# A change to a kernel

A Trainium2 kernel in Tile for eight cores. Each change is traced through the code before it is run; then its result is given, and at the end why.

## The inputs

From the reference program:

~~~python
kernel_name = 'mk_seq_postln_d1_jaxref_r8_731139'
~~~

The reference program's inputs, by name, type and shape, before any split over the cores:

~~~text
L0_attn_inputs_embeds: bfloat16 [8, 256, 128]
L0_attn_Wqkv: bfloat16 [12, 384, 128]
L0_attn_bqkv: bfloat16 [12, 384]
L0_attn_Wproj: bfloat16 [12, 128, 128]
L0_attn_bproj: bfloat16 [12, 128]
L0_ffn_q_w: bfloat16 [128, 128]
L0_ffn_k_w: bfloat16 [128, 128]
L0_ffn_v_w: bfloat16 [128, 128]
L0_ffn_out_w: bfloat16 [128, 128]
L0_ffn_gate_w: bfloat16 [128, 128]
L0_ffn_gate_b: bfloat16 [128]
L0_ffn_scale_w: bfloat16 [16, 8]
L0_ffn_n1_g: bfloat16 [128]
L0_ffn_n1_b: bfloat16 [128]
L0_ffn_n2_g: bfloat16 [128]
L0_ffn_n2_b: bfloat16 [128]
L0_ffn_moe_gate_w: bfloat16 [128, 8]
L0_ffn_moe_gate_b: bfloat16 [8]
L0_ffn_w1: bfloat16 [8, 128, 256]
L0_ffn_b1: bfloat16 [8, 256]
L0_ffn_ln_g: bfloat16 [8, 256]
L0_ffn_ln_b: bfloat16 [8, 256]
L0_ffn_w2: bfloat16 [8, 256, 128]
L0_ffn_b2: bfloat16 [8, 128]
L0_ffn_res_scale: bfloat16 [8]
~~~

## The kernel

This version passes the check below.

~~~python
import ml_dtypes
import numpy as np
from concourse import mybir
BF = mybir.dt.bfloat16
F32 = mybir.dt.float32
U32 = mybir.dt.uint32
ALU = mybir.AluOpType
ACT = mybir.ActivationFunctionType
AX = mybir.AxisListType
NL = 12
NE = 7
SC = 8.0 ** -0.5
EPS = 1e-5
ENG = {mybir.EngineType.PE, mybir.EngineType.DVE, mybir.EngineType.Activation}
C_ID, C_ID2, C_BLK, C_TRI, C_IOTA, C_CM = 0, 128, 256, 384, 400, 416
CW = C_CM + 512
def input_shard_spec():
    return {"L0_attn_inputs_embeds": (("core_a", "core_b", "hbm"), None, None)}
def kernel(tc, ins, outs):
    nc = tc.nc
    V, S, G, T, SP = nc.vector, nc.scalar, nc.gpsimd, nc.tensor, nc.sync
    def I(n):
        a = ins["L0_" + n]
        return a[(slice(None),) * len(a.shape)]
    x_in = I("attn_inputs_embeds")
    out = outs[0]
    with tc.sbuf_pool(name="const", bufs=1) as cp, tc.sbuf_pool(name="work", bufs=2) as wk:
        def ct(shape, dt, name):
            return cp.tile(shape, dt, name=name)
        bf = ml_dtypes.bfloat16
        cst = np.zeros((128, CW), dtype=bf)
        p = np.arange(128)
        eye = np.eye(128)
        cst[:, C_ID:C_ID + 128] = eye
        cst[:, C_ID2:C_ID2 + 128] = 2 * eye
        blk_np = (p[:, None] // 8 == p[None, :] // 8).astype(np.float32)
        cst[:, C_BLK:C_BLK + 128] = blk_np
        cst[:, C_TRI:C_TRI + NL] = p[:, None] <= np.arange(NL)[None, :]
        cst[:, C_IOTA:C_IOTA + 8] = np.arange(8)[None, :]
        for j in range(4):
            cst[:, C_CM + 128 * j:C_CM + 128 * (j + 1)] = ((p // 8) % 4 == j)[None, :]
        cst_d = nc.inline_tensor(cst, name="cst_tab")
        K = ct([128, CW], BF, "K")
        xT0 = ct([128, 256], BF, "xT0")
        WqkvT = [ct([128, 384], BF, f"WqkvT{l}") for l in range(NL)]
        WpT = ct([128, NL, 128], BF, "WpT")
        Wp = ct([128, NL, 128], BF, "Wp")
        bq = ct([128, 384], BF, "bq")
        bp = ct([128, 128], BF, "bp")
        V.memset(bq[:], 0.0)
        V.memset(bp[:], 0.0)
        wq_src = I("attn_Wqkv")
        wp_src = I("attn_Wproj")
        SP.dma_start_transpose(out=xT0[:].unsqueeze(1), in_=x_in[0])
        S.dma_start(out=K[:, 0:C_CM], in_=cst_d[:, 0:C_CM])
        S.dma_start(out=bq[:NL], in_=I("attn_bqkv"))
        S.dma_start(out=bp[:NL], in_=I("attn_bproj"))
        SP.dma_start_transpose(out=WqkvT[0][:].unsqueeze(1), in_=wq_src[0])
        SP.dma_start(out=Wp[:, 0:2], in_=wp_src[0:2].rearrange("l a b -> a l b"))
        SP.dma_start_transpose(out=WqkvT[1][:].unsqueeze(1), in_=wq_src[1])
        SP.dma_start_transpose(out=WpT[:, 0:2].rearrange("p l c -> p (l c)").unsqueeze(1), in_=wp_src[0:2].rearrange("l a b -> (l a) b"))
        SP.dma_start_transpose(out=WqkvT[2][:].unsqueeze(1), in_=wq_src[2])
        SP.dma_start_transpose(out=WqkvT[3][:].unsqueeze(1), in_=wq_src[3])
        SP.dma_start(out=Wp[:, 2:6], in_=wp_src[2:6].rearrange("l a b -> a l b"))
        SP.dma_start_transpose(out=WpT[:, 2:6].rearrange("p l c -> p (l c)").unsqueeze(1), in_=wp_src[2:6].rearrange("l a b -> (l a) b"))
        for l in range(4, 7):
            SP.dma_start_transpose(out=WqkvT[l][:].unsqueeze(1), in_=wq_src[l])
        SP.dma_start(out=Wp[:, 6:12], in_=wp_src[6:12].rearrange("l a b -> a l b"))
        SP.dma_start_transpose(out=WpT[:, 6:12].rearrange("p l c -> p (l c)").unsqueeze(1), in_=wp_src[6:12].rearrange("l a b -> (l a) b"))
        for l in range(7, 12):
            SP.dma_start_transpose(out=WqkvT[l][:].unsqueeze(1), in_=wq_src[l])
        qw = ct([128, 128], BF, "qw"); kw = ct([128, 128], BF, "kw"); vw = ct([128, 128], BF, "vw")
        ow = ct([128, 128], BF, "ow"); gw = ct([128, 128], BF, "gw")
        for t, n in ((qw, "q_w"), (kw, "k_w"), (vw, "v_w"), (ow, "out_w"), (gw, "gate_w")):
            G.dma_start(out=t[:], in_=I("ffn_" + n))
        scol = ct([128, 1], BF, "scol")
        G.dma_start(out=scol[:], in_=I("ffn_scale_w").rearrange("h (d o) -> (h d) o", o=1))
        gbcol = ct([128, 1], BF, "gbcol")
        G.dma_start(out=gbcol[:], in_=I("ffn_gate_b").rearrange("(d o) -> d o", o=1))
        G.dma_start(out=K[:, C_CM:CW], in_=cst_d[:, C_CM:CW])
        lnr = ct([128, 4, 128], BF, "lnr")
        for i, n in enumerate(("n1_g", "n1_b", "n2_g", "n2_b")):
            SP.dma_start(out=lnr[:, i], in_=I("ffn_" + n).partition_broadcast(128))
        mgw = ct([128, 8], BF, "mgw")
        SP.dma_start(out=mgw[:], in_=I("ffn_moe_gate_w"))
        mgb = ct([128, 8], BF, "mgb")
        SP.dma_start(out=mgb[:], in_=I("ffn_moe_gate_b").partition_broadcast(128))
        W1 = ct([128, NE, 256], BF, "W1")
        SP.dma_start(out=W1[:], in_=I("ffn_w1")[1:8].rearrange("e c f -> c e f"))
        W2 = ct([128, NE, 2, 128], BF, "W2")
        for fc in range(2):
            SP.dma_start(out=W2[:, :, fc], in_=I("ffn_w2")[1:8, fc * 128:(fc + 1) * 128].rearrange("e p d -> p e d"))
        tab = ct([128, 3, 256], BF, "tab")
        tab2 = ct([128, 129], BF, "tab2")
        G.memset(tab[:], 0.0)
        G.memset(tab2[:], 0.0)
        for i, n in enumerate(("b1", "ln_g", "ln_b")):
            SP.dma_start(out=tab[:8, i], in_=I("ffn_" + n))
        SP.dma_start(out=tab2[:8, 0:128], in_=I("ffn_b2"))
        SP.dma_start(out=tab2[:8, 128:129], in_=I("ffn_res_scale").rearrange("(e o) -> e o", o=1))
        ident = K[:, C_ID:C_ID + 128]
        id2 = K[:, C_ID2:C_ID2 + 128]
        blk = K[:, C_BLK:C_BLK + 128]
        tri = K[:, C_TRI:C_TRI + NL]
        iota = K[:, C_IOTA:C_IOTA + 8]
        ones = ct([128, 128], BF, "ones")
        V.memset(ones[:], 1.0)
        epsc = ct([128, 1], F32, "epsc")
        V.memset(epsc[:], EPS)
        warm = ct([128, 1], F32, "warm")
        S.activation(warm[:], epsc[:], ACT.Sqrt)
        mask = ct([128, 128], F32, "mask")
        V.tensor_scalar(mask[:], blk, SC, None, op0=ALU.mult)
        va = ct([128, 2, 16, 9], BF, "va")
        G.memset(va[:, :, :, 8:9], 1.0)
        mq = [ct([128, 2, 128], BF, f"mq{j}") for j in range(4)]
        for j in range(4):
            G.memset(mq[j][:], 0.0)
        oh = ct([128, 2, 128], BF, "oh")
        G.memset(oh[:], 0.0)
        def ln_stats(chunks, name):
            st = wk.tile([128, 2, 6], F32, name="st_" + name)
            mv = wk.tile([128, 2, 2], F32, name="mv_" + name)
            sd = wk.tile([128, 2], F32, name="sd_" + name)
            r = wk.tile([128, 2], F32, name="rs_" + name)
            for i in range(2):
                V.bn_stats(st[:, i], chunks[i])
            for i in range(2):
                V.bn_aggr(mv[:, i], st[:, i])
            S.activation(sd[:], mv[:, :, 1], ACT.Sqrt, bias=epsc[:, 0:1])
            V.reciprocal(r[:], sd[:])
            return mv, r
        h = ct([128, 2, 128], BF, "h")
        qcol = ct([128, NL], F32, "qcol")
        cbp = ct([128, NL], F32, "cbp")
        BDq = ct([128, 128], BF, "BDq")
        kwm = ct([128, 4, 128], BF, "kwm")
        with tc.psum_pool(name="pl", bufs=1) as pp:
            def pt(shape, tag, dt=F32, bufs=1):
                return pp.tile(shape, dt, name=tag, tag=tag, bufs=bufs)
            xv = xT0[:].rearrange("c (p j) -> c j p", j=2)
            with tc.manual_schedule(engines=ENG):
                XZ = pt([128, 512], "XZ")
                Xa = XZ[:, 0:256]
                Za = XZ[:, 256:512].rearrange("p (j c) -> p j c", j=2)
                def mmx(o, lhsT, rhs, start):
                    T.matmul(o, lhsT=lhsT, rhs=rhs, start=start, stop=True, skip_group_check=True)
                def kv_bias(l):
                    ps = [pt([128, 256], f"pkv{j}") for j in range(2)]
                    for j in range(2):
                        mmx(ps[j][:], K[:, C_ID + l:C_ID + l + 1].to_broadcast([128, 128]), bq[:, 128:384], True)
                    return ps
                def kv_x(ps, xs, l):
                    for j in range(2):
                        mmx(ps[j][:], xs[j], WqkvT[l][:, 128:384], False)
                def kv_evac(ps):
                    KV = [wk.tile([128, 256], BF, name=f"KV{j}", tag=f"KV{j}", bufs=2) for j in range(2)]
                    V.tensor_copy(KV[0][:], ps[0][:])
                    S.copy(KV[1][:], ps[1][:])
                    return KV
                def mk_P(l):
                    pP = pt([128, 384], "P")
                    mmx(pP[:], Wp[:, l], WqkvT[l + 1][:], True)
                    return pP
                pq = pt([128, 256], "pq")
                pkv = kv_bias(0)
                kv_x(pkv, [xv[:, 0], xv[:, 1]], 0)
                KV = kv_evac(pkv)
                mmx(pq[:], WqkvT[0][:, 0:128], xv, True)
                c0 = pt([128, 384], "P")
                mmx(c0[:, 0:NL], bq[:, 0:128], K[:, C_ID:C_ID + NL], True)
                mmx(c0[:, NL:2 * NL], bp[:], tri, True)
                S.copy(qcol[:], c0[:, 0:NL])
                S.copy(cbp[:], c0[:, NL:2 * NL])
                qT = wk.tile([128, 256], BF, name="qT", tag="qT", bufs=2)
                S.activation(qT[:], pq[:], ACT.Identity, bias=qcol[:, 0:1])
                mmx(Xa, ident, xv, True)
                xh = wk.tile([128, 256], BF, name="xh", tag="xh", bufs=2)
                pP = mk_P(0)
                for l in range(NL):
                    last = l == NL - 1
                    pM = pt([128, 128], "pM")
                    T.matmul(pM[:], lhsT=KV[0][:, 0:128], rhs=KV[0][:, 128:256], start=True, stop=False)
                    T.matmul(pM[:], lhsT=KV[1][:, 0:128], rhs=KV[1][:, 128:256], start=False, stop=True)
                    if l == 0:
                        for j in range(2):
                            mmx(Za[:, j], xv[:, j], id2, False)
                            mmx(Za[:, j], ones[:], bp[:], False)
                        S.activation(xh[:], Xa, ACT.Identity, bias=cbp[:, 0:1])
                    if not last:
                        P = wk.tile([128, 384], BF, name="P", tag="Ps", bufs=2)
                        V.tensor_copy(P[:], pP[:])
                        npkv = kv_bias(l + 1)
                        if l + 1 < NL - 1:
                            pP = mk_P(l + 1)
                    M = wk.tile([128, 128], BF, name="M", tag="M", bufs=2)
                    V.tensor_tensor(M[:], pM[:], mask[:], op=ALU.mult)
                    y = [wk.tile([128, 128], BF, name=f"y{j}", tag=f"y{j}", bufs=2) for j in range(2)]
                    for j in range(2):
                        py = pt([128, 128], f"py{j}")
                        mmx(py[:], M[:], qT[:, j * 128:(j + 1) * 128], True)
                        (V.tensor_copy if j == 0 else S.copy)(y[j][:], py[:])
                    if not last:
                        kv_x(npkv, [xh[:, 0:128], xh[:, 128:256]], l + 1)
                        npq = pt([128, 256], "pq")
                        mmx(npq[:], WqkvT[l + 1][:, 0:128], xh[:], True)
                        for j in range(2):
                            mmx(npkv[j][:], y[j][:], P[:, 128:384], False)
                        KV = kv_evac(npkv)
                        for j in range(2):
                            mmx(npq[:, j * 128:(j + 1) * 128], P[:, 0:128], y[j][:], False)
                        qT = wk.tile([128, 256], BF, name="qT", tag="qT", bufs=2)
                        S.activation(qT[:], npq[:], ACT.Identity, bias=qcol[:, l + 1:l + 2])
                        if l < NL - 2:
                            for j in range(2):
                                mmx(Xa[:, j * 128:(j + 1) * 128], WpT[:, l], y[j][:], False)
                    for j in range(2):
                        mmx(Za[:, j], y[j][:], WpT[:, l], False)
                    if l < NL - 2:
                        xh = wk.tile([128, 256], BF, name="xh", tag="xh", bufs=2)
                        S.activation(xh[:], Xa, ACT.Identity, bias=cbp[:, l + 1:l + 2])
                    if l == 8:
                        BD = ct([128, 128], BF, "BD")
                        sc32 = ct([128, 1], F32, "sc32")
                        G.tensor_copy(sc32[:], scol[:])
                        gbh = ct([128, 1], F32, "gbh")
                        G.tensor_scalar(gbh[:], gbcol[:], 0.5, None, op0=ALU.mult)
                        V.tensor_scalar(BD[:], blk, sc32[:, 0:1], None, op0=ALU.mult)
                        G.tensor_tensor(kwm[:], kw[:].unsqueeze(1).to_broadcast([128, 4, 128]),
                                        K[:, C_CM:CW].rearrange("p (j d) -> p j d", j=4), op=ALU.mult)
                    if l == 10:
                        pqt = pt([128, 128], "P", dt=BF)
                        T.transpose(pqt[:], qw[:], ident)
                        qwT = ct([128, 128], BF, "qwT")
                        S.copy(qwT[:], pqt[:])
                        pbd = pt([128, 128], "P")
                        mmx(pbd[:], qwT[:], BD[:], True)
                        S.copy(BDq[:], pbd[:])
            mv, r = ln_stats([Za[:, 0], Za[:, 1]], "l1")
            nmr = wk.tile([128, 1], F32, name="nmr")
            V.scalar_tensor_tensor(nmr[:], mv[:, 1, 0:1], -1.0, r[:, 1:2], op0=ALU.mult, op1=ALU.mult)
            V.tensor_scalar(h[:, 0], Za[:, 0], mv[:, 0, 0:1], r[:, 0:1], op0=ALU.subtract, op1=ALU.mult)
            S.activation(h[:, 1], Za[:, 1], ACT.Identity, scale=r[:, 1:2], bias=nmr[:, 0:1])
        hT = ct([128, 256], BF, "hT")
        km = ct([128, 4, 256], BF, "km")
        qs = ct([128, 256], BF, "qs")
        hb = ct([128, 2, 128], F32, "hb")
        x1 = ct([128, 2, 128], BF, "x1")
        x2 = ct([128, 2, 128], F32, "x2")
        with tc.psum_pool(name="pa", bufs=1) as pp:
            def pt(shape, tag, dt=F32, bufs=1):
                return pp.tile(shape, dt, name=tag, tag=tag, bufs=bufs)
            def mmx(o, lhsT, rhs, start=True):
                T.matmul(o, lhsT=lhsT, rhs=rhs, start=start, stop=True, skip_group_check=True)
            with tc.manual_schedule(engines=ENG):
                pot = pt([128, 512], "po")
                po = pot[:, 0:288].rearrange("p (i h d) -> p i h d", i=2, h=16)
                tr = pot[:, 288:416].bitcast(BF)
                pth = [pt([128, 128], "S", dt=BF, bufs=3) for _ in range(2)]
                for j in range(2):
                    T.transpose(pth[j][:], h[:, j], ident)
                V.tensor_copy(hT[:, 0:128], pth[0][:])
                S.copy(hT[:, 128:256], pth[1][:])
                pz = pt([128, 1024], "ST", bufs=2)
                pk = pt([128, 4, 256], "ST", bufs=2)
                pv = pt([128, 2, 128], "S", bufs=3)
                mmx(pz[:, 0:256], BDq[:], hT[:])
                mmx(pk[:, 0], kwm[:, 0], hT[:])
                mmx(pz[:, 512:768], qw[:], hT[:])
                for j in range(1, 4):
                    mmx(pk[:, j], kwm[:, j], hT[:])
                for j in range(2):
                    mmx(pv[:, j], hT[:, j * 128:(j + 1) * 128], vw[:])
                th = wk.tile([128, 256], F32, name="th")
                S.activation(th[:], pz[:, 0:256], ACT.Tanh, scale=0.5)
                V.tensor_scalar(km[:, 0], pk[:, 0], SC, None, op0=ALU.mult)
                V.scalar_tensor_tensor(qs[:], th[:], 1.0, pz[:, 512:768], op0=ALU.add, op1=ALU.mult)
                S.activation(km[:, 1], pk[:, 1], ACT.Copy, scale=SC)
                S.activation(km[:, 2:4], pk[:, 2:4], ACT.Copy, scale=SC)
                S.copy(va[:, :, :, 0:8], pv[:].rearrange("p i (h d) -> p i h d", h=16))
                def s_tile(k):
                    j, g = k // 4, k % 4
                    ps = pt([128, 2, 256], "S", bufs=3)
                    sl = slice(32 * g, 32 * g + 32)
                    return [lambda i=i: mmx(ps[:, i], qs[sl, i * 128:(i + 1) * 128], km[sl, j]) for i in range(2)], ps
                def s_max(k, ps):
                    j, g = k // 4, k % 4
                    V.tensor_reduce(mq[j][:, :, 32 * g:32 * g + 1], ps[:], axis=AX.X, op=ALU.max, negate=True)
                def run(*fs):
                    for f in fs:
                        f()
                def trans(j):
                    for i in range(2):
                        T.transpose(tr[:, i * 128:(i + 1) * 128], mq[j][:, i], ident)
                    mT = wk.tile([128, 256], BF, name="mT", tag="mT", bufs=2)
                    S.copy(mT[:], tr)
                    return mT
                def st_unit(j, gp, mT):
                    st = pt([128, 2, 2, 256], "ST", bufs=2)
                    ops = []
                    for kc in range(2):
                        for g2 in range(2):
                            sl = slice(32 * (gp * 2 + g2), 32 * (gp * 2 + g2) + 32)
                            ops.append(lambda g2=g2, kc=kc, sl=sl: mmx(st[:, g2, kc], km[sl, j, kc * 128:(kc + 1) * 128], qs[sl, :]))
                        for g2 in range(2):
                            sl = slice(32 * (gp * 2 + g2), 32 * (gp * 2 + g2) + 32)
                            ops.append(lambda g2=g2, kc=kc, sl=sl: mmx(st[:, g2, kc], ones[sl, :], mT[sl, :], False))
                    return ops, st
                EX = {}
                def expo(j, gp, st):
                    ex = wk.tile([128, 2, 2, 256], BF, name="ex", tag="ex", bufs=6)
                    S.activation(ex[:], st[:], ACT.Exp)
                    EX[j, gp] = ex
                def pvm(j, gp):
                    ex = EX[j, gp]
                    for g2 in range(2):
                        hd = (gp * 2 + g2) * 4 + j
                        for qc in range(2):
                            for kc in range(2):
                                mmx(po[:, qc, hd], ex[:, g2, kc, qc * 128:(qc + 1) * 128], va[:, kc, hd], kc == 0)
                tiles = {}
                def S_(k):
                    ops, ps = s_tile(k)
                    tiles[k] = ps
                    return ops
                for k in range(6):
                    run(*S_(k))
                    s_max(k, tiles[k])
                for j in range(4):
                    mT = trans(j)
                    if j >= 2:
                        pvm(j - 2, 0)
                        pvm(j - 2, 1)
                    for gp in range(2):
                        a = 4 * j + 6 + 2 * gp
                        if a < 16:
                            sa, sb = S_(a), S_(a + 1)
                            o, st = st_unit(j, gp, mT)
                            run(sa[0], sa[1], o[0], o[1], sb[0], o[2], o[3], sb[1], o[4], o[5], o[6], o[7])
                            s_max(a, tiles[a])
                            s_max(a + 1, tiles[a + 1])
                        else:
                            o, st = st_unit(j, gp, mT)
                            run(*o)
                        expo(j, gp, st)
                for j in (2, 3):
                    for gp in range(2):
                        pvm(j, gp)
            rl = wk.tile([128, 2, 16], F32, name="rl")
            V.reciprocal(rl[:], po[:, :, :, 8])
            at = wk.tile([128, 2, 16, 8], BF, name="at")
            for i in range(2):
                V.tensor_tensor(at[:, i], po[:, i, :, 0:8], rl[:, i].unsqueeze(2).to_broadcast([128, 16, 8]), op=ALU.mult)
            pat = [pt([128, 128], "S", dt=BF, bufs=3) for _ in range(2)]
            aT = wk.tile([128, 256], BF, name="aT")
            for i in range(2):
                T.transpose(pat[i][:], at[:, i].rearrange("p h d -> p (h d)"), ident)
                (V.tensor_copy if i == 0 else S.copy)(aT[:, i * 128:(i + 1) * 128], pat[i][:])
            pg = pt([128, 1024], "ST", bufs=2)
            mmx(pg[:, 0:256], gw[:], aT[:])
            tg = wk.tile([128, 256], BF, name="tg")
            S.activation(tg[:], pg[:, 0:256], ACT.Tanh, scale=0.5, bias=gbh[:, 0:1])
            ga = wk.tile([128, 256], BF, name="ga")
            V.scalar_tensor_tensor(ga[:], tg[:], 1.0, aT[:], op0=ALU.add, op1=ALU.mult)
            x1p = wk.tile([128, 2, 128], F32, name="x1p")
            for i in range(2):
                pw = pt([128, 128], "S", bufs=3)
                mmx(pw[:], ga[:, i * 128:(i + 1) * 128], ow[:])
                V.scalar_tensor_tensor(x1p[:, i], pw[:], 0.5, h[:, i], op0=ALU.mult, op1=ALU.add)
            mv, r = ln_stats([x1p[:, 0], x1p[:, 1]], "n1")
            for i in range(2):
                t1 = wk.tile([128, 128], F32, name="t1")
                V.scalar_tensor_tensor(t1[:], x1p[:, i], mv[:, i, 0:1], lnr[:, 0], op0=ALU.subtract, op1=ALU.mult)
                V.scalar_tensor_tensor(x1[:, i], t1[:], r[:, i:i + 1], lnr[:, 1], op0=ALU.mult, op1=ALU.add)
            for i in range(2):
                G.tensor_scalar(x2[:, i], x1[:, i], 2.0, None, op0=ALU.mult)
                G.tensor_tensor(hb[:, i], h[:, i], lnr[:, 3], op=ALU.add)
        with tc.psum_pool(name="pm", bufs=1) as pp:
            def pt(shape, tag, dt=F32, bufs=1):
                return pp.tile(shape, dt, name=tag, tag=tag, bufs=bufs)
            def mmx(o, lhsT, rhs, start=True):
                T.matmul(o, lhsT=lhsT, rhs=rhs, start=start, stop=True, skip_group_check=True)
            x1T = wk.tile([128, 256], BF, name="x1T")
            for i in range(2):
                px = pt([128, 128], "tr", dt=BF, bufs=2)
                T.transpose(px[:], x1[:, i], ident)
                (V.tensor_copy if i == 0 else S.copy)(x1T[:, i * 128:(i + 1) * 128], px[:])
            plg = [pt([128, 8], "hh", bufs=2) for i in range(2)]
            for i in range(2):
                mmx(plg[i][:], ident, mgb[:])
                mmx(plg[i][:], x1T[:, i * 128:(i + 1) * 128], mgw[:], False)
            mx = wk.tile([128, 2, 8], F32, name="mx")
            ix = wk.tile([128, 2, 8], U32, name="ix")
            ch = wk.tile([128, 2], F32, name="ch")
            for i in range(2):
                V.max(mx[:, i], plg[i][:])
            for i in range(2):
                V.max_index(ix[:, i], mx[:, i], plg[i][:])
            V.tensor_tensor(ch[:], ix[:, :, 0], ix[:, :, 1], op=ALU.max)
            for i in range(2):
                V.tensor_scalar(oh[:, i, 0:8], iota, ch[:, i:i + 1], None, op0=ALU.is_equal)
            B = ct([128, 8, 256], BF, "B")
            xm = ct([128, 8, 256], BF, "xm")
            ph = [pt([128, 256], "hh", bufs=2) for i in range(2)]
            ohT = wk.tile([128, 256], BF, name="ohT")
            sg = wk.tile([128, 2, 256], BF, name="sg")
            def bmask(k):
                pb = pt([128, 2, 256], "pb", bufs=3)
                n = min(2, NE - 2 * k)
                for i in range(2):
                    for e2 in range(n):
                        mmx(pb[:, e2, i * 128:(i + 1) * 128], oh[:, i, 2 * k + e2 + 1:2 * k + e2 + 2].to_broadcast([128, 128]), ident)
                return pb[:, 0:n], slice(2 * k, 2 * k + n), n
            def w1mm(sl):
                for e in range(sl.start, sl.stop):
                    for i in range(2):
                        mmx(ph[i][:], xm[:, e, i * 128:(i + 1) * 128], W1[:, e], False)
            xb = lambda n: x1T[:].unsqueeze(1).to_broadcast([128, n, 256])
            pb0, sl0, n0 = bmask(0)
            V.tensor_tensor(xm[:, sl0], xb(2), pb0, op=ALU.mult)
            pbs = [(pb0, sl0)]
            for k in range(1, 4):
                pbk, slk, n = bmask(k)
                S.copy(B[:, slk], pbk)
                if k == 1:
                    for i in range(2):
                        pot_ = pt([128, 128], "tr", dt=BF, bufs=2)
                        T.transpose(pot_[:], oh[:, i], ident)
                        V.tensor_copy(ohT[:, i * 128:(i + 1) * 128], pot_[:])
                        mmx(ph[i][:], ohT[:, i * 128:(i + 1) * 128], tab[:, 0])
                    w1mm(sl0)
                V.tensor_tensor(xm[:, slk], xb(n), B[:, slk], op=ALU.mult)
                w1mm(slk)
            S.copy(B[:, sl0], pb0)
            for i in range(2):
                psg = pt([128, 256], "tr", bufs=2)
                mmx(psg[:], ohT[:, i * 128:(i + 1) * 128], tab[:, 1])
                S.copy(sg[:, i], psg[:])
            mv, r = ln_stats([ph[0][:], ph[1][:]], "ex")
            pgt = [pt([128, 2, 128], "pb", bufs=3) for _ in range(2)]
            gT = ct([128, 2, 256], BF, "gT")
            hn = wk.tile([128, 2, 256], BF, name="hn")
            t2 = wk.tile([128, 2, 256], BF, name="t2")
            for i in range(2):
                V.scalar_tensor_tensor(t2[:, i], ph[i][:], mv[:, i, 0:1], sg[:, i], op0=ALU.subtract, op1=ALU.mult)
            for i in range(2):
                V.tensor_scalar(hn[:, i], t2[:, i], r[:, i:i + 1], None, op0=ALU.mult)
                for fc in range(2):
                    mmx(pgt[i][:, fc], tab[:, 2, fc * 128:(fc + 1) * 128], ohT[:, i * 128:(i + 1) * 128])
                    mmx(pgt[i][:, fc], hn[:, i, fc * 128:(fc + 1) * 128], ident, False)
                S.activation(gT[:, :, i * 128:(i + 1) * 128], pgt[i][:], ACT.Gelu)
            po = [pt([128, 129], "hh", bufs=2) for i in range(2)]
            for i in range(2):
                mmx(po[i][:], ohT[:, i * 128:(i + 1) * 128], tab2[:])
            for e in range(NE):
                gm = wk.tile([128, 2, 256], BF, name="gm", tag="gm", bufs=4)
                V.tensor_tensor(gm[:], gT[:], B[:, e].unsqueeze(1).to_broadcast([128, 2, 256]), op=ALU.mult)
                for i in range(2):
                    for fc in range(2):
                        mmx(po[i][:, 0:128], gm[:, fc, i * 128:(i + 1) * 128], W2[:, e, fc], False)
            rs = wk.tile([128, 2], F32, name="rs")
            prs = pt([128, 2], "tr", bufs=2)
            for i in range(2):
                mmx(prs[:, i:i + 1], ohT[:, i * 128:(i + 1) * 128], tab2[:, 128:129])
            S.copy(rs[:], prs[:])
            u = wk.tile([128, 2, 128], F32, name="u")
            for i in range(2):
                V.scalar_tensor_tensor(u[:, i], po[i][:, 0:128], rs[:, i:i + 1], x2[:, i], op0=ALU.mult, op1=ALU.add)
            mv, r = ln_stats([u[:, 0], u[:, 1]], "n2")
            w = wk.tile([128, 2, 128], F32, name="w")
            t3 = wk.tile([128, 2, 128], F32, name="t3")
            for i in range(2):
                V.scalar_tensor_tensor(t3[:, i], u[:, i], mv[:, i, 0:1], lnr[:, 2], op0=ALU.subtract, op1=ALU.mult)
            for i in range(2):
                V.scalar_tensor_tensor(w[:, i], t3[:, i], r[:, i:i + 1], hb[:, i], op0=ALU.mult, op1=ALU.add)
            mv, r = ln_stats([w[:, 0], w[:, 1]], "fin")
            mine = ct([128, 256], BF, "mine")
            for i in range(2):
                V.tensor_scalar(mine[:, i * 128:(i + 1) * 128], w[:, i], mv[:, i, 0:1], r[:, i:i + 1], op0=ALU.subtract, op1=ALU.mult)
        every = ct([128, 8, 256], BF, "every")
        with tc.collective(replica_groups=[list(range(8))], shared_outs=[every[:]], sems=1) as cc:
            (recv,) = cc.sems
            cc.remote_dma_broadcast_einops(every[:], mine[:], remote_sem=recv, repeat="R p f -> S p R f")
            cc.wait_inc(recv, 16, acquire=[every[:]])
        SP.dma_start(out=out.rearrange("r (p j) c -> p r (j c)", j=2), in_=every[:])
~~~

## The check

Each version is built for the chip and then run in the instruction-level simulator with its race detector on. The run must end, and the outputs must be finite and agree with the reference within bounds. A version can fail by a data race, a semaphore race, a deadlock, NaN or inf, wrong values, a read of memory that it has not written, or a refusal by the build. The simulator fills memory that was never written with NaN and refuses most reads of bytes that still belong to an earlier tile. Tile gives a tile its slot at its first write; tiles of one tag take their slots in the order in which the code first writes them, while other ready work may be reordered; a deadlock over slots is found when the kernel is built.

## Change 1, to the kernel above

~~~diff
--- before.py
+++ after.py
@@ -113,9 +113,9 @@
         V.tensor_scalar(mask[:], blk, SC, None, op0=ALU.mult)
         va = ct([128, 2, 16, 9], BF, "va")
         G.memset(va[:, :, :, 8:9], 1.0)
-        mq = [ct([128, 2, 128], BF, f"mq{j}") for j in range(4)]
-        for j in range(4):
-            G.memset(mq[j][:], 0.0)
+        mq = [ct([128, 2, 2, 32], BF, f"mq{u}") for u in range(8)]
+        for u in range(8):
+            G.memset(mq[u][:], 0.0)
         oh = ct([128, 2, 128], BF, "oh")
         G.memset(oh[:], 0.0)
         def ln_stats(chunks, name):
@@ -130,7 +130,7 @@
             S.activation(sd[:], mv[:, :, 1], ACT.Sqrt, bias=epsc[:, 0:1])
             V.reciprocal(r[:], sd[:])
             return mv, r
-        h = ct([128, 2, 128], BF, "h")
+        h = [ct([128, 128], BF, f"h{i}") for i in range(2)]
         qcol = ct([128, NL], F32, "qcol")
         cbp = ct([128, NL], F32, "cbp")
         BDq = ct([128, 128], BF, "BDq")
@@ -237,12 +237,11 @@
                         mmx(pbd[:], qwT[:], BD[:], True)
                         S.copy(BDq[:], pbd[:])
             mv, r = ln_stats([Za[:, 0], Za[:, 1]], "l1")
-            nmr = wk.tile([128, 1], F32, name="nmr")
-            V.scalar_tensor_tensor(nmr[:], mv[:, 1, 0:1], -1.0, r[:, 1:2], op0=ALU.mult, op1=ALU.mult)
-            V.tensor_scalar(h[:, 0], Za[:, 0], mv[:, 0, 0:1], r[:, 0:1], op0=ALU.subtract, op1=ALU.mult)
-            S.activation(h[:, 1], Za[:, 1], ACT.Identity, scale=r[:, 1:2], bias=nmr[:, 0:1])
+            S.activation(warm[:], epsc[:], ACT.Exp)
+            for i in range(2):
+                V.tensor_scalar(h[i][:], Za[:, i], mv[:, i, 0:1], r[:, i:i + 1], op0=ALU.subtract, op1=ALU.mult)
         hT = ct([128, 256], BF, "hT")
-        km = ct([128, 4, 256], BF, "km")
+        km = [ct([128, 256], BF, f"km{j}") for j in range(4)]
         qs = ct([128, 256], BF, "qs")
         hb = ct([128, 2, 128], F32, "hb")
         x1 = ct([128, 2, 128], BF, "x1")
@@ -255,97 +254,104 @@
             with tc.manual_schedule(engines=ENG):
                 pot = pt([128, 512], "po")
                 po = pot[:, 0:288].rearrange("p (i h d) -> p i h d", i=2, h=16)
-                tr = pot[:, 288:416].bitcast(BF)
-                pth = [pt([128, 128], "S", dt=BF, bufs=3) for _ in range(2)]
+                trr = pot[:, 288:352].bitcast(BF)
+                UN = [(0, 0), (1, 0), (0, 1), (1, 1), (2, 0), (3, 0), (2, 1), (3, 1)]
+                def s_tile():
+                    return pt([128, 2, 256], "S", bufs=3)
+                def st_tile():
+                    return pt([128, 2, 2, 256], "ST", bufs=2)
+                pth = [pt([128, 128], "ST", dt=BF, bufs=2) for _ in range(2)]
                 for j in range(2):
-                    T.transpose(pth[j][:], h[:, j], ident)
+                    T.transpose(pth[j][:], h[j][:], ident)
                 V.tensor_copy(hT[:, 0:128], pth[0][:])
                 S.copy(hT[:, 128:256], pth[1][:])
-                pz = pt([128, 1024], "ST", bufs=2)
-                pk = pt([128, 4, 256], "ST", bufs=2)
-                pv = pt([128, 2, 128], "S", bufs=3)
-                mmx(pz[:, 0:256], BDq[:], hT[:])
-                mmx(pk[:, 0], kwm[:, 0], hT[:])
-                mmx(pz[:, 512:768], qw[:], hT[:])
+                pz, pq, pk0 = pt([128, 256], "S", bufs=3), pt([128, 256], "S", bufs=3), pt([128, 256], "S", bufs=3)
+                pk13 = pt([128, 4, 256], "ST", bufs=2)
+                pv = pt([128, 2, 128], "ST", bufs=2)
+                mmx(pz[:], BDq[:], hT[:])
+                mmx(pq[:], qw[:], hT[:])
+                mmx(pk0[:], kwm[:, 0], hT[:])
                 for j in range(1, 4):
-                    mmx(pk[:, j], kwm[:, j], hT[:])
+                    mmx(pk13[:, j - 1], kwm[:, j], hT[:])
                 for j in range(2):
                     mmx(pv[:, j], hT[:, j * 128:(j + 1) * 128], vw[:])
                 th = wk.tile([128, 256], F32, name="th")
-                S.activation(th[:], pz[:, 0:256], ACT.Tanh, scale=0.5)
-                V.tensor_scalar(km[:, 0], pk[:, 0], SC, None, op0=ALU.mult)
-                V.scalar_tensor_tensor(qs[:], th[:], 1.0, pz[:, 512:768], op0=ALU.add, op1=ALU.mult)
-                S.activation(km[:, 1], pk[:, 1], ACT.Copy, scale=SC)
-                S.activation(km[:, 2:4], pk[:, 2:4], ACT.Copy, scale=SC)
+                S.activation(th[:], pz[:], ACT.Tanh, scale=0.5)
+                S.activation(km[0][:], pk0[:], ACT.Copy, scale=SC)
+                V.scalar_tensor_tensor(qs[:], th[:], 1.0, pq[:], op0=ALU.add, op1=ALU.mult)
+                S.activation(km[1][:], pk13[:, 0], ACT.Copy, scale=SC)
                 S.copy(va[:, :, :, 0:8], pv[:].rearrange("p i (h d) -> p i h d", h=16))
-                def s_tile(k):
-                    j, g = k // 4, k % 4
-                    ps = pt([128, 2, 256], "S", bufs=3)
+                for j in range(2, 4):
+                    S.activation(km[j][:], pk13[:, j - 1], ACT.Copy, scale=SC)
+                SB, EX, STT = {}, {}, {}
+                def s_ops(k):
+                    j, gp = UN[k // 2]
+                    g = 2 * gp + k % 2
+                    SB[k] = ps = s_tile()
                     sl = slice(32 * g, 32 * g + 32)
-                    return [lambda i=i: mmx(ps[:, i], qs[sl, i * 128:(i + 1) * 128], km[sl, j]) for i in range(2)], ps
-                def s_max(k, ps):
-                    j, g = k // 4, k % 4
-                    V.tensor_reduce(mq[j][:, :, 32 * g:32 * g + 1], ps[:], axis=AX.X, op=ALU.max, negate=True)
-                def run(*fs):
-                    for f in fs:
-                        f()
-                def trans(j):
-                    for i in range(2):
-                        T.transpose(tr[:, i * 128:(i + 1) * 128], mq[j][:, i], ident)
-                    mT = wk.tile([128, 256], BF, name="mT", tag="mT", bufs=2)
-                    S.copy(mT[:], tr)
-                    return mT
-                def st_unit(j, gp, mT):
-                    st = pt([128, 2, 2, 256], "ST", bufs=2)
+                    return [lambda i=i: mmx(ps[:, i], qs[sl, i * 128:(i + 1) * 128], km[j][sl]) for i in range(2)]
+                def s_max(k):
+                    V.tensor_reduce(mq[k // 2][:, :, k % 2, 0:1], SB[k][:], axis=AX.X, op=ALU.max, negate=True)
+                def kq_ops(u):
+                    j, gp = UN[u]
+                    STT[u] = st = st_tile()
                     ops = []
                     for kc in range(2):
                         for g2 in range(2):
                             sl = slice(32 * (gp * 2 + g2), 32 * (gp * 2 + g2) + 32)
-                            ops.append(lambda g2=g2, kc=kc, sl=sl: mmx(st[:, g2, kc], km[sl, j, kc * 128:(kc + 1) * 128], qs[sl, :]))
-                        for g2 in range(2):
-                            sl = slice(32 * (gp * 2 + g2), 32 * (gp * 2 + g2) + 32)
-                            ops.append(lambda g2=g2, kc=kc, sl=sl: mmx(st[:, g2, kc], ones[sl, :], mT[sl, :], False))
-                    return ops, st
-                EX = {}
-                def expo(j, gp, st):
-                    ex = wk.tile([128, 2, 2, 256], BF, name="ex", tag="ex", bufs=6)
-                    S.activation(ex[:], st[:], ACT.Exp)
-                    EX[j, gp] = ex
-                def pvm(j, gp):
-                    ex = EX[j, gp]
+                            ops.append(lambda g2=g2, kc=kc, sl=sl: mmx(st[:, g2, kc], km[j][sl, kc * 128:(kc + 1) * 128], qs[sl, :]))
+                    return ops
+                def m_mm(u, mT):
+                    st = STT[u]
+                    for kc in range(2):
+                        for i in range(2):
+                            for g2 in range(2):
+                                sl = slice(32 * (2 * i + g2), 32 * (2 * i + g2) + 32)
+                                mmx(st[:, g2, kc, i * 128:(i + 1) * 128], ones[sl, :], mT[sl, :], False)
+                def trans(u):
+                    tr = trr
+                    T.transpose(tr, mq[u][:].rearrange("p i g s -> p (i g s)"), ident)
+                    return tr
+                def mT_evac(u, tr, eng):
+                    mT = wk.tile([128, 128], BF, name="mT", tag="mT", bufs=3)
+                    eng(mT[:], tr)
+                    return mT
+                def expo(u):
+                    EX[u] = [wk.tile([128, 2, 256], BF, name=f"ex{g}", tag=f"ex{g}", bufs=4) for g in range(2)]
+                    for g2 in range(2):
+                        S.activation(EX[u][g2][:], STT[u][:, g2], ACT.Exp)
+                def pvm(u):
+                    j, gp = UN[u]
                     for g2 in range(2):
                         hd = (gp * 2 + g2) * 4 + j
                         for qc in range(2):
                             for kc in range(2):
-                                mmx(po[:, qc, hd], ex[:, g2, kc, qc * 128:(qc + 1) * 128], va[:, kc, hd], kc == 0)
-                tiles = {}
-                def S_(k):
-                    ops, ps = s_tile(k)
-                    tiles[k] = ps
-                    return ops
-                for k in range(6):
-                    run(*S_(k))
-                    s_max(k, tiles[k])
-                for j in range(4):
-                    mT = trans(j)
-                    if j >= 2:
-                        pvm(j - 2, 0)
-                        pvm(j - 2, 1)
-                    for gp in range(2):
-                        a = 4 * j + 6 + 2 * gp
-                        if a < 16:
-                            sa, sb = S_(a), S_(a + 1)
-                            o, st = st_unit(j, gp, mT)
-                            run(sa[0], sa[1], o[0], o[1], sb[0], o[2], o[3], sb[1], o[4], o[5], o[6], o[7])
-                            s_max(a, tiles[a])
-                            s_max(a + 1, tiles[a + 1])
-                        else:
-                            o, st = st_unit(j, gp, mT)
-                            run(*o)
-                        expo(j, gp, st)
-                for j in (2, 3):
-                    for gp in range(2):
-                        pvm(j, gp)
+                                mmx(po[:, qc, hd], EX[u][g2][:, kc, qc * 128:(qc + 1) * 128], va[:, kc, hd], kc == 0)
+                for k in range(2):
+                    for f in s_ops(k):
+                        f()
+                for u in range(9):
+                    if u >= 3:
+                        pvm(u - 3)
+                    if u >= 1:
+                        tr = trans(u - 1)
+                    sa = s_ops(2 * u + 2) if u < 7 else []
+                    kq = kq_ops(u - 1) if u >= 1 else []
+                    sb = s_ops(2 * u + 3) if u < 7 else []
+                    order = sa[:1] + kq[:2] + sa[1:] + kq[2:] + sb
+                    for f in order:
+                        f()
+                    if u < 8:
+                        s_max(2 * u)
+                        s_max(2 * u + 1)
+                    if u >= 1:
+                        mT = mT_evac(u - 1, tr, V.tensor_copy if u == 8 else S.copy)
+                        m_mm(u - 1, mT)
+                    if u >= 2:
+                        expo(u - 2)
+                expo(7)
+                pvm(6)
+                pvm(7)
             rl = wk.tile([128, 2, 16], F32, name="rl")
             V.reciprocal(rl[:], po[:, :, :, 8])
             at = wk.tile([128, 2, 16, 8], BF, name="at")
@@ -366,7 +372,7 @@
             for i in range(2):
                 pw = pt([128, 128], "S", bufs=3)
                 mmx(pw[:], ga[:, i * 128:(i + 1) * 128], ow[:])
-                V.scalar_tensor_tensor(x1p[:, i], pw[:], 0.5, h[:, i], op0=ALU.mult, op1=ALU.add)
+                V.scalar_tensor_tensor(x1p[:, i], pw[:], 0.5, h[i][:], op0=ALU.mult, op1=ALU.add)
             mv, r = ln_stats([x1p[:, 0], x1p[:, 1]], "n1")
             for i in range(2):
                 t1 = wk.tile([128, 128], F32, name="t1")
@@ -374,7 +380,7 @@
                 V.scalar_tensor_tensor(x1[:, i], t1[:], r[:, i:i + 1], lnr[:, 1], op0=ALU.mult, op1=ALU.add)
             for i in range(2):
                 G.tensor_scalar(x2[:, i], x1[:, i], 2.0, None, op0=ALU.mult)
-                G.tensor_tensor(hb[:, i], h[:, i], lnr[:, 3], op=ALU.add)
+                G.tensor_tensor(hb[:, i], h[i][:], lnr[:, 3], op=ALU.add)
         with tc.psum_pool(name="pm", bufs=1) as pp:
             def pt(shape, tag, dt=F32, bufs=1):
                 return pp.tile(shape, dt, name=tag, tag=tag, bufs=bufs)
~~~

### Trace

1. Hunks in order.
 - `mq` goes from four [128,2,128] tiles to eight [128,2,2,32], all zeroed.
 - `h` becomes two [128,128] tiles.
 - `nmr` goes. A warm `Exp` is added, and both halves of `h` are made by `V.tensor_scalar`.
 - `km` becomes four [128,256] tiles.
 - In pool `pa`, `pth` moves to tag "ST" and `pz`, `pq`, `pk0` to "S". `pk13` and `pv` use "ST". The transpose strip shrinks to `trr` = `pot[:, 288:352]`.
 - The score loop is rewritten as a pipeline over eight units `UN`. `kq_ops` and `m_mm` replace `st_unit`, and `ex0`/`ex1` (4 bufs) replace `ex`.
 - The later reads of `h` become `h[i][:]`.

2. PSUM space: "po" is 2 KiB, one bank. "S" is at most [128,2,256] fp32, one bank times 3. "ST" is at most 1024 fp32, two banks times 2. That is 1+3+4 = 8 banks, all there are. It fits.

3. Renamed reads. `h[0]` and `h[1]` are written from `Za` before the transposes, the `x1p` operation and the `hb` operation read them. `warm` is a written [128,1] tile and `epsc` is memset. `km[0]` comes from `pk0`; `km[1]` to `km[3]` come from `pk13[:, 0]` to `pk13[:, 2]`. The fourth plane of `pk13` is never written or read. No unwritten byte is consumed here.

4. Could the slots of "S" lock? The order is `pz`, `pq`, `pk0`, then k = 0, 1, 2, and so on. k=0, 1 and 2 wait for the Tanh, `qs` and `km[0]`. At u=0, `sb` is k=3 and needs the slot that `s_max(0)` frees, although `s_max(0)` stands later in the code. That reduction is on the Vector engine and needs only k=0, already issued on PE, so no cycle forms. At u=4, k=11 needs `s_max(8)`, whose matmuls were issued at u=3. At u=6, k=15 needs `s_max(12)`, likewise earlier. The waits always point at earlier PE work.

5. The slots of "ST": `pth` takes two; `pk13` and `pv` follow once the two copies are done. Unit 0 at u=1 needs a slot that the `va` copy or the `km[3]` copy frees, both already in the Scalar stream. Unit 2 at u=3 needs `expo(0)`, issued at u=2. Unit 7 at u=8 needs `expo(5)`, issued at u=7. `EX[4]` at u=6 reuses a buffer of `EX[0]`, whose `pvm(0)` ran at u=3. Nothing closes into a ring.

6. Is the layout of `mT` right? `s_max(k)` writes `mq[k//2][:, :, k%2, 0:1]`, shape [128,2,1]. The flattened row is i*64 + g*32 + s. After the transpose, partition 32*(2i+g) holds minus the maximum for query half i and head g, with zeros in the other 31 rows. `m_mm` takes `sl = 32 * (2 * i + g2)` and writes columns `i * 128:(i + 1) * 128`. The indices agree with `UN` and with `hd`.

7. The transpose strip shares the bank of `po`. Each `po` group is a kc=0 start followed directly by kc=1, with no transpose between, so no open group loses its bits. `mT_evac` reads the strip before the next iteration's `pvm`, since `m_mm` on PE depends on `mT`. Tile serializes two engines within one tensor's bank, which covers the PE write against the Scalar read.

8. Does the accumulation in `st` survive the new order? For [128,2,2,256] fp32, `st[:, g2, kc]` starts at byte g2*2048 + kc*1024, so kc=0 and kc=1 of one g2 share one bank. `kq_ops` lists kc0/g0, kc0/g1, kc1/g0, kc1/g1, each through `mmx` with default `start=True`. Only later does `m_mm` add with `False`.

9. Running unit 0 at u=1 for bank g2=0.
 - kq[0] starts: the bits of columns 0 to 255 are set and hold scores.
 - kq[2] starts on columns 256 to 511. The Trainium skill's PSUM page states that a `first_mm` matmul clears the bits of the whole 2 KiB bank on the quadrants written, not only its own columns. The bits of columns 0 to 255 are now clear, their data kept.
 - `m_mm` with kc=0 writes columns 0 to 127 and 128 to 255 without start. The bits are clear, so it overwrites.
 - `m_mm` with kc=1 finds set bits and adds.

10. The removed `st_unit` put the `ones` matmuls of kc=0 before the start of kc=1, so its bits were still set at that moment. The split into `kq_ops` and `m_mm` loses that order. The same holds for units 1 to 7 and for bank g2=1. No error is raised: `skip_group_check=True`, and the skill says only a comparison catches this.

11. Consequence: for keys of chunk 0, `expo` computes exp(-max) instead of exp(score - max). For chunk 1 it is right. The row sum in column 8 of `po` uses the same weights, so the result is finite: a softmax in which half of the keys carry score zero. Is it large enough? The scale of `ffn_q_w`, `ffn_k_w` and `ffn_scale_w` is not printed. Small weights would make the scores nearly flat and the error could drown; larger scores reach `x1p`, the routing and the output.

12. A second question: in `m_mm`, bank g2 takes row tile 2i+g2 for i=0 and i=1, so rows 0 to 31 and 64 to 95 both write bank 0. The Trainium skill's PSUM page warns that different row tiles may not access one bank at the same time, and queue order alone separates these. One matmul on the other bank lies between them. A collision is possible; it is not certain from the lines.

13. Remaining places: `trans` writes 128 bf16 in 64 words at unit step, whole aligned pairs. At u=8 the evacuation uses `V.tensor_copy`, legal from PSUM. After the loop "S" and "ST" are free for `pat` and `pg`.

14. Weighing: the overwritten kc=0 scores happen on every schedule, in all eight units, and give finite values. The row-tile meeting is only possible. The open point is whether the score magnitudes make the error exceed the bounds. The forecast is wrong values, with some chance that flat scores hide them.

Verdict before the run: it gives wrong values (chance of passing: 28 in 100).

### Result

The version failed with a data race.

~~~text
concourse.bass_interp.WorkerRaceCondition: Worker process crashed during simulation: 1 (exit code 1), 2 (exit code 1), 3 (exit code 1), 4 (exit code 1), 5 (exit code 1), 6 (exit code 1), 7 (exit code 1), 8 (exit code 1)
Worker 1 raised bass_rust.PsumBankConflict: PSUM bank conflict (core 0): PE WRITE(ST_795) and the earlier PE WRITE(ST_795) both use PSUM bank 3, partitions 0-31, and nothing orders them: the earlier instruction is PE instruction #488 and engine PE is only synchronized with PE instructions through #470. PSUM collision: two Tensor Engine matmuls from different row tiles (stationary operands at SBUF partitions 0 and 64, tiling mode 32x128) write the same PSUM bank quadrant (partitions 0-127 and 0-127) without ordering. The PE array runs different row tiles of one tiling mode concurrently; on trn2 [cut]
Prior Instruction I-809 :  PE Matmult wait:S[Activation_88]>=62 out=[dt.float32@ST_795_set:[[1024, 128], [1, 128]]] in=[dt.bfloat16@mT_807_set:[[128, 32], [1, 128]], dt.bfloat16@ones_180_set:[[128, 32], [1, 128]]] start_tensor_calc=False stop_tensor_calc=True tile_size=(32, 128) tile_position=(0, 0) ldweights=False  layer=timed_kernel
Current Instruction I-811 :  PE Matmult out=[dt.float32@ST_795_set+128:[[1024, 128], [1, 128]]] in=[dt.bfloat16@mT_807_set+8192:[[128, 32], [1, 128]], dt.bfloat16@ones_180_set+8192:[[128, 32], [1, 128]]] start_tensor_calc=False stop_tensor_calc=True tile_size=(32, 128) tile_position=(64, 0) ldweights=False  layer=timed_kernel
Prior Instruction Traceback:
File "kernel.py", line 349, in kernel
m_mm(u - 1, mT)
File "kernel.py", line 310, in m_mm
mmx(st[:, g2, kc, i * 128:(i + 1) * 128], ones[sl, :], mT[sl, :], False)
File "kernel.py", line 253, in mmx
T.matmul(o, lhsT=lhsT, rhs=rhs, start=start, stop=True, skip_group_check=True)
~~~

## Trying a fix

Step 12: prior I-809 (#488, row 0) and current I-811 (row 64) write ST_795, bank 3; PE is synchronized through #470; the message is cut. Step 9's overwrite needs mending too. Each bank needs one row tile and one start. Identity columns select the half, keeping one transpose.

~~~diff
--- before.py
+++ after.py
@@ -292,5 +292,5 @@
                     return [lambda i=i: mmx(ps[:, i], qs[sl, i * 128:(i + 1) * 128], km[j][sl]) for i in range(2)]
                 def s_max(k):
-                    V.tensor_reduce(mq[k // 2][:, :, k % 2, 0:1], SB[k][:], axis=AX.X, op=ALU.max, negate=True)
+                    V.tensor_reduce(mq[k // 2][:, UN[k // 2][1], k % 2, 0:2].unsqueeze(2), SB[k][:], axis=AX.X, op=ALU.max, negate=True)
                 def kq_ops(u):
                     j, gp = UN[u]
@@ -300,13 +300,16 @@
                         for g2 in range(2):
                             sl = slice(32 * (gp * 2 + g2), 32 * (gp * 2 + g2) + 32)
-                            ops.append(lambda g2=g2, kc=kc, sl=sl: mmx(st[:, g2, kc], km[j][sl, kc * 128:(kc + 1) * 128], qs[sl, :]))
+                            ops.append(lambda g2=g2, kc=kc, sl=sl: mmx(st[:, g2, kc], km[j][sl, kc * 128:(kc + 1) * 128], qs[sl, :], kc == 0))
                     return ops
                 def m_mm(u, mT):
                     st = STT[u]
+                    gp = UN[u][1]
                     for kc in range(2):
                         for i in range(2):
                             for g2 in range(2):
-                                sl = slice(32 * (2 * i + g2), 32 * (2 * i + g2) + 32)
-                                mmx(st[:, g2, kc, i * 128:(i + 1) * 128], ones[sl, :], mT[sl, :], False)
+                                r0 = 32 * (gp * 2 + g2)
+                                sl = slice(r0, r0 + 32)
+                                sel = K[sl, C_ID + r0 + i:C_ID + r0 + i + 1].to_broadcast([32, 128])
+                                mmx(st[:, g2, kc, i * 128:(i + 1) * 128], sel, mT[sl, :], False)
                 def trans(u):
                     tr = trr
~~~

Every score and maximum matmul of a head now uses row tile 2*gp+g2, so within a unit each ST bank sees one row tile. Only kc=0 starts; kc=1 overwrites cleared bits, and both then take their maxima. Tile sizes and slots stay as they were. The risks are the 32-row broadcast stationary operand, the unsqueezed reduction output, and a later fault hidden by the early stop at unit 0. They weigh less than the recounted indices. Chance of passing: 85 in 100.

The patched version passed the check.

The run confirms that the patched kernel ends without a race and within bounds; it was not run on a chip. The patch cures both faults without adding a wait and keeps the eight units and their single transposes. Neither fault's hunks were tested alone. "Each bank needs one row tile and one start" is too strong: two row tiles may share a bank if a wait orders them, and the removed `st_unit` used two starts in one bank, with the maxima of kc=0 added before the start of kc=1.

## Why change 1 failed

The rule is in the message and on the Trainium skill's PSUM page: different row tiles may not access one bank at the same time, and software must synchronize them. The removed `st_unit` took a bank's score and `ones` matmuls from the same `sl`, so one row tile served each bank of a unit. A chip would be harmed: the page measured error 1004 at four or more fp32 columns; these write 128.

The trace in hindsight. Step 12 found the very pair but closed it as "A collision is possible; it is not certain from the lines", noting that one matmul on the other bank lies between. The Trainium skill's tensor page has matmuls of different row tiles starting about 4 ns apart and running concurrently, so an intervening matmul of the same tiling mode, without a wait, orders nothing. No semaphore wait stands between i=0 and i=1 in `m_mm`, so the pair was unordered in every unit, and step 14 ranked it too low.

The second fault, steps 8 to 10, agrees with the PSUM page. The failing run stopped before any comparison, so its wrong values were never shown by a run, nor whether they would exceed the bounds. In the patched version `kc == 0` is the start flag of the score matmuls, so kc=1 overwrites on clear bits and leaves those of kc=0 set.

To carry over. When matmuls whose operands cover fewer than 128 rows are regrouped, list the row tile and tiling mode of each write per PSUM bank and 32-partition quadrant: two different row tiles of one tiling mode writing one quadrant of one bank without a wait or an explicit drain between them is a conflict even with other matmuls in between.
